# A change to a kernel

A Trainium2 kernel in raw Bass. Each change is traced through the code before it is run; then its result is given, and at the end why.

## The inputs

The reference program's inputs, by name, type and shape:

~~~text
x: float32 [128, 64, 384]
adj: float32 [128, 64, 64]
L0_gnn_Wl: float32 [2, 384, 384]
L0_gnn_bl: float32 [2, 384]
L0_gnn_Ws: float32 [2, 384, 384]
L0_gnn_bs: float32 [2, 384]
L0_gnn_Wr: float32 [2, 384, 384]
L0_gnn_br: float32 [2, 384]
L0_gnn_ln_w: float32 [2, 384]
L0_gnn_ln_b: float32 [2, 384]
L1_gnn_W_left: float32 [384, 384]
L1_gnn_b_left: float32 [384]
L1_gnn_W_self: float32 [384, 384]
L1_gnn_b_self: float32 [384]
L1_gnn_W_right: float32 [384, 384]
L1_gnn_b_right: float32 [384]
L1_gnn_gamma: float32 [384]
L1_gnn_beta: float32 [384]
~~~

## The kernel

This version passes the check below. Parts that the changes do not touch are left out, as marked.

~~~python
import concourse.bass as bass
from concourse import mybir
from contextlib import ExitStack
F32 = mybir.dt.float32
F32R = mybir.dt.float32r
ALU = mybir.AluOpType
ACT = mybir.ActivationFunctionType
AX = mybir.AxisListType
P = 128
NODES = 64
D = 384
CH = D // P
DX = D + 2
TILES = 64
PAIRS = TILES // 2
PHASES = 3
STEPS = PHASES * PAIRS
SCALE = float(D) ** -0.5
LN_EPS = 1e-5
GNN_EPS = 1e-12
GUARD = 1e-10
WARM_UP = 3
HI, LO = 0, 1
LEFT, RIGHT, SELF = 0, 1, 2
ROW_GAMMA, ROW_BETA, ROW_LEFT, ROW_RIGHT, ROW_SELF = range(5)
PIECES = 3 * CH
Q = 32
QUARTERS = P // Q
RUN = 2 * CH * Q
PASSES = ((HI, HI), (HI, LO), (LO, HI))
HALVES = (slice(0, NODES), slice(NODES, P))
class Step:
    def __init__(self, phase, half, parity):
        self.half, self.parity = half, parity
        self.n = 2 * half + parity
        self.phase = self.n // PAIRS if isinstance(half, int) else phase
        self.g = self.n - PAIRS * self.phase
        self.bounded = self.phase != 1
        self.normal = self.n - (PAIRS if self.phase == 2 else 0)
    def before_bounded(self):
        return self.normal if self.bounded else PAIRS
    def ahead(self, k):
        parity = self.parity + k
        return Step(self.phase, self.half + parity // 2, parity % 2)
    def exists(self):
        return not isinstance(self.n, int) or 0 <= self.n < STEPS
    def tile(self, k):
        return 2 * self.n + k
    def slot(self, k):
        return bass.ds(2 * self.g + k, 1)
def at_least(eng, sem, value):
    if not isinstance(value, int) or value > 0:
        eng.wait_ge(sem, value)
PIECES_IN = {1: 2, PAIRS - 4: 1, PAIRS - 3: 2, PAIRS - 2: 2, PAIRS - 1: 2}
def pieces_of(s):
    if not isinstance(s.n, int) or s.phase + 1 == PHASES or s.g not in PIECES_IN:
        return []
    first = sum(count for g, count in PIECES_IN.items() if g < s.g)
    return [(s.phase + 1, first + i) for i in range(PIECES_IN[s.g])]
def walk(eng, body):
    for phase in range(PHASES):
        first, last = phase * PAIRS // 2, (phase + 1) * PAIRS // 2 - 1
        body(Step(phase, first, 0))
        body(Step(phase, first, 1))
        with eng.Fori(first + 1, last - 1) as half:
            body(Step(phase, half, 0))
            body(Step(phase, half, 1))
        for half in (last - 1, last):
            body(Step(phase, half, 0))
            body(Step(phase, half, 1))
def adj_gnn_program(nc, x, adj, weights, vectors, identity, triangles, out):
    x_pairs = x.rearrange("(g k p) d -> g p k d", k=2, p=P)
    out_pairs = out.rearrange("(g k p) d -> g p k d", k=2, p=P)
    squares = nc.dram_tensor("squares", (2, P, QUARTERS, RUN), F32, kind="Internal").ap()
    ctx = ExitStack()
    with ctx:
        def sb(name, shape, dt=F32):
            return ctx.enter_context(nc.sbuf_tensor(name, shape, dt))
        def bank(name):
            return ctx.enter_context(nc.psum_tensor(name, [P, 512], F32))
        def sem(name):
            return ctx.enter_context(nc.semaphore(name))
# ... lines 83 to 86 left out
        ident_r = sb("ident_r", [P, P], F32R)
        tri = sb("tri", [P, 5, NODES])
        nodes = sb("nodes", [P, 2 * D])
        turned = sb("turned", [P, QUARTERS, RUN])
        node_t = sb("node_t", [P, 2, 2, CH, 2, P], F32R)
        side_parts = sb("side_parts", [P, 2, 2, DX], F32R)
        score = sb("score", [P, 2, NODES])
        edge = sb("edge", [P, 2, NODES])
        cross = sb("cross", [P, 2, P], F32R)
        own_edge = sb("own_edge", [P, 2, NODES])
        edge_block = sb("edge_block", [P, 2, 2, P])
        attn_t = sb("attn_t", [P, 2, 2, 2, P], F32R)
        adj_in = sb("adj_in", [P, 2, NODES])
        context = sb("context", [P, 2, D])
        row_max = sb("row_max", [P, 2], F32R)
        max_bias = sb("max_bias", [P, 2])
        max_diag = sb("max_diag", [P, 2, NODES], F32R)
        same_graph = sb("same_graph", [P, P], F32R)
        total = sb("total", [P, 2, 2])
# ... lines 106 to 119 left out
        ident = ident_r[:, :].bitcast(F32)
        first_raw = rows[:, TILES - PIECES:TILES]
        side_bank = [[bank("left_bank0"), bank("left_bank1")], [bank("right_bank0"), bank("right_bank1")]]
        context_bank = [bank("context_bank0"), bank("context_bank1")]
        score_bank = bank("score_bank")
        edge_bank = bank("edge_bank")
        first_bank = [edge_bank, score_bank]
        max_rows = edge_bank[:, 0:2 * NODES].rearrange("p (k i) -> p k i", k=2)
        score_copy = cross[:, :, 0:NODES]
        scores4 = score_bank[:, :].rearrange("p (k a j) -> p k a j", k=2, a=2)
        source = nodes[:, :].rearrange("p (k d) -> p k d", k=2)
        source_blocks = nodes[:, :].rearrange("p (n q y) -> p q n y", q=QUARTERS, y=Q)
        moved = nodes[:, :].rearrange("p (a e) -> p a e", a=QUARTERS)
        moved_rows = nodes[:, :].rearrange("p (a n r) -> p n a r", a=QUARTERS, r=Q)
        identity_in = sem("identity_in")
        triangles_in = sem("triangles_in")
        piece_in = [sem("piece_in0"), sem("piece_in1")]
        bias_rows_in = [sem("bias_rows_in0"), sem("bias_rows_in1")]
        norm_rows_in = [sem("norm_rows_in0"), sem("norm_rows_in1")]
# ... lines 139 to 157 left out
        squares_out = sem("squares_out")
        nodes_in = sem("nodes_in")
        first_moved = sem("first_moved")
        first_rounded = sem("first_rounded")
        node_hi = sem("node_hi")
        node_lo = sem("node_lo")
        scored = sem("scored")
        cross_copied = sem("cross_copied")
        cross_turned = sem("cross_turned")
        score_summed = sem("score_summed")
        max_done = sem("max_done")
        max_placed = sem("max_placed")
        max_bias_done = sem("max_bias_done")
        max_spread = sem("max_spread")
        total_done = sem("total_done")
        shift_done = sem("shift_done")
        exp_done = sem("exp_done")
        edge_done = sem("edge_done")
        own_done = sem("own_done")
# ... lines 177 to 198 left out
        def vector_row(phase, v, extra=0):
            return vector_rows[:, phase % 2, v * D:(v + 1) * D + extra]
        def node_rows(s, part):
            return node_t[:, s.parity, :, :, part].rearrange("p k c (a r) -> p (k c) a r", r=Q)
        def piece_part(phase, i, part):
            return weight[:, phase % 2, i // CH, i % CH, part]
        block = ctx.enter_context(nc.Block())
        @block.sync
        def _(sp):
            def load_x(s):
                at_least(sp, in_stats_done, 2 * s.n - 2)
                sp.dma_start(rows[:, bass.ds(2 * s.g, 2), :],
                             x_pairs[bass.ds(s.g, 1)].rearrange("g p k d -> p (g k) d")).then_inc(x_in[s.parity], 16)
            def load_residual(s):
                at_least(sp, post_done, s.tile(0) - 2)
                sp.dma_start(rows[:, bass.ds(2 * s.g, 2), :],
                             x_pairs[bass.ds(s.g, 1)].rearrange("g p k d -> p (g k) d")).then_inc(residual_in[s.parity], 16)
            def load_adj(s):
                at_least(sp, edge_done, s.n)
                sp.dma_start(adj_in[:, :, :], adj[:, bass.ds(2 * s.g, 2), :]).then_inc(adj_arrived, 16)
            def load_piece(phase, i):
                n = (phase - 1) * PIECES + i
                at_least(sp, piece_lo, n - 1)
                sp.dma_start(piece[:, n % 2], weights[phase, i]).then_inc(piece_in[n % 2], 16)
            def load_bias_rows(phase):
                if phase > 1:
                    for side in (LEFT, RIGHT):
                        sp.wait_ge(side_seeded[side], 2 * PAIRS * (phase - 1))
                    sp.wait_ge(self_seeded, 2 * PAIRS * (phase - 1))
                sp.dma_start(vector_rows[:, phase % 2, ROW_LEFT * D:(ROW_SELF + 1) * D].rearrange("p (v d) -> p v d", d=D),
                             vectors[phase, ROW_LEFT:ROW_SELF + 1].partition_broadcast(P)).then_inc(bias_rows_in[phase % 2], 16)
            def load_norm_rows(phase):
                if phase > 1:
                    sp.wait_ge(post_done, 2 * PAIRS * (phase - 1))
                sp.dma_start(vector_rows[:, phase % 2, ROW_GAMMA * D:(ROW_BETA + 1) * D].rearrange("p (v d) -> p v d", d=D),
                             vectors[phase, ROW_GAMMA:ROW_BETA + 1].partition_broadcast(P)).then_inc(norm_rows_in[phase % 2], 16)
            def store(s):
                at_least(sp, post_done, s.tile(2))
                sp.dma_start(out_pairs[bass.ds(s.g, 1)].rearrange("g p k d -> p (g k) d"), rows[:, bass.ds(2 * s.g, 2), :])\
                  .then_inc(out_written[s.parity], 16)
            def write_squares(s):
                sp.dma_start(squares[s.parity], turned[:, :, :]).then_inc(squares_out, 16)
            def read_squares(s):
                for q in range(QUARTERS):
                    sp.dma_start(moved[q * Q:(q + 1) * Q], squares[s.parity].rearrange("(a y) q e -> q y a e", y=Q)[q])\
                      .then_inc(nodes_in, 16)
            def body(s):
                prev, nxt, after, third, fourth = s.ahead(-1), s.ahead(1), s.ahead(2), s.ahead(3), s.ahead(4)
                if fourth.exists() and fourth.phase == 0:
                    load_x(fourth)
                if nxt.exists():
                    load_adj(nxt)
                for phase, i in pieces_of(s):
                    load_piece(phase, i)
                if s.phase == 1:
                    load_residual(s)
                if isinstance(s.n, int) and s.g == PAIRS - 3 and s.phase + 1 < PHASES:
                    load_bias_rows(s.phase + 1)
                    load_norm_rows(s.phase + 1)
                if third.exists():
                    sp.wait_ge(nodes_turned, third.n - 1)
                elif after.exists():
                    sp.wait_ge(node_lo, after.n)
                    sp.wait_ge(squares_out, 16 * (after.n - 1))
                if after.exists():
                    read_squares(after)
                if third.exists():
                    write_squares(third)
                if prev.exists() and prev.phase == 2:
                    store(prev)
            def load_first(w):
                sp.dma_start(first_raw[:, w * CH:(w + 1) * CH], weights[0, w * CH:(w + 1) * CH].rearrange("c p e -> p c e"))\
                  .then_inc(first_in[w], 16)
            def load_first_bias(w):
                sp.dma_start(vector_row(0, ROW_LEFT + w), vectors[0, ROW_LEFT + w].partition_broadcast(P)).then_inc(first_bias_in[w], 16)
# ... lines 274 to 290 left out
            for k in range(2):
                sp.wait_ge(post_done, final.tile(k) + 1)
                sp.dma_start(out_pairs[final.g, :, k], rows[:, 2 * final.g + k]).then_inc(out_written[final.parity], 16)
            sp.wait_ge(out_written[0], 16 * PAIRS // 2)
            sp.wait_ge(out_written[1], 16 * (PAIRS // 2 + 1))
        @block.tensor
        def _(pe):
            def transpose_first(s):
                at_least(pe, score_summed, 2 * s.n)
                for k in range(2):
                    pe.wait_ge(source_ready, s.tile(k) + 1)
                    for c in range(CH):
                        mm = nc.tensor.transpose(first_bank[k][:, c * P:(c + 1) * P], source[:, k, c * P:(c + 1) * P], ident)
                    mm.then_inc(first_moved, 1)
            def scores(s):
                pe.wait_ge(node_hi, s.n + 1)
                pe.wait_ge(node_lo, s.n + 1)
                at_least(pe, score_summed, 2 * s.n)
                for k in range(2):
                    for c in range(CH):
                        t = node_t[:, s.parity, k, c].rearrange("p a r -> p (a r)")
                        mm = nc.tensor.matmul(score_bank[:, k * 256:(k + 1) * 256], t[:, 0:P], t,
                                              start=(k == 0 and c == 0), stop=(c == CH - 1), skip_group_check=True)
                mm.then_inc(scored, 1)
            def turn_cross(s):
                pe.wait_ge(cross_copied, s.n + 1)
                for k in range(2):
                    mm = nc.tensor.matmul(score_bank[:, k * 256:k * 256 + P], cross[:, k], ident_r[:, :],
                                          start=False, stop=True, skip_group_check=True)
                mm.then_inc(cross_turned, 1)
            def spread_max(s):
                pe.wait_ge(max_placed, s.n + 1 - PAIRS)
                nc.tensor.matmul(edge_bank[:, 0:2 * NODES], same_graph[:, :], max_diag[:, :, :].rearrange("p k i -> p (k i)"),
                                 start=True, stop=True).then_inc(max_spread, 1)
            def project(s, k, w, bank, done, within=None):
                for c in range(CH):
                    if c == CH - 1 and within is not None:
                        within()
                    for a, b in PASSES:
                        mm = nc.tensor.matmul(bank[:, 0:D], node_t[:, s.parity, k, c, a], weight[:, s.phase % 2, w, c, b],
                                              start=False, stop=(c, a) == (CH - 1, LO), skip_group_check=True)
                        if (c, a) == (CH - 1, LO):
                            mm.then_inc(done, 1)
            def weights_split(s, k, w):
                if isinstance(s.n, int) and s.g == 0 and k == 0:
                    if s.phase == 0:
                        pe.wait_ge(first_lo[w], CH)
                    else:
                        pe.wait_ge(piece_lo, (s.phase - 1) * PIECES + (w + 1) * CH)
            def project_side(s, k, side, within=None):
                pe.wait_ge(node_hi, s.n + 1)
                pe.wait_ge(node_lo, s.n + 1)
                pe.wait_ge(side_seeded[side], s.tile(k) + 1)
                weights_split(s, k, side)
                project(s, k, side, side_bank[side][k], side_product[side], within=within)
            def project_self(s, k):
                pe.wait_ge(self_seeded, s.tile(k) + 1)
                weights_split(s, k, SELF)
                project(s, k, SELF, context_bank[k], self_product)
            def weigh(s, k):
                pe.wait_ge(attn_hi, s.n + 1)
                pe.wait_ge(attn_lo, s.n + 1)
                pe.wait_ge(self_scaled, s.tile(k) + 1)
                for side in (RIGHT, LEFT):
                    pe.wait_ge(side_hi[side], s.tile(k) + 1)
                    pe.wait_ge(side_lo[side], s.tile(k) + 1)
                    for a, b in PASSES:
                        mm = nc.tensor.matmul(context_bank[k][:, 0:DX], attn_t[:, a, k, 1 - side], side_parts[:, side, b],
                                              start=False, stop=(side == LEFT and a == LO), skip_group_check=True)
                mm.then_inc(context_product, 1)
            def body(s):
                prev, nxt = s.ahead(-1), s.ahead(1)
                project_side(s, 0, RIGHT)
                if prev.exists():
                    weigh(prev, 1)
                project_side(s, 0, LEFT)
                if isinstance(s.n, int) and s.n == 0:
                    transpose_first(nxt)
                project_self(s, 0)
                if nxt.exists():
                    scores(nxt)
                project_side(s, 1, RIGHT)
                if nxt.exists():
                    turn_cross(nxt)
                weigh(s, 0)
                project_side(s, 1, LEFT, within=(lambda: spread_max(nxt)) if nxt.exists() and not nxt.bounded else None)
                project_self(s, 1)
            def open_bank(bank):
                return nc.tensor.matmul(bank[:, :], edge_block[:, 0, 0],
                                        edge_block[:, :, :, :].rearrange("p k u r -> p (k u r)"), start=True, stop=True)
            pe.wait_ge(consts_set, 1)
            for k in range(2):
                open_bank(side_bank[RIGHT][k])
                open_bank(side_bank[LEFT][k])
                mm = open_bank(context_bank[k])
            mm.then_inc(banks_open, 1)
            pe.wait_ge(ident_rounded, 1)
            start = Step(0, 0, 0)
            transpose_first(start)
            scores(start)
            open_bank(edge_bank)
            turn_cross(start)
            walk(pe, body)
            weigh(Step(2, STEPS // 2 - 1, 1), 1)
        @block.scalar
        def _(act):
            def fill_source(s, k):
                if isinstance(s.n, int) and s.n in (1, 2):
                    act.wait_ge(first_moved, 2 * s.n)
                elif isinstance(s.n, int) and s.n == 3:
                    act.wait_ge(nodes_turned, 1)
                elif not isinstance(s.n, int) or s.n > 3:
                    act.wait_ge(node_lo, s.n - 1)
                if s.phase == 1:
                    nc.scalar.activation(source[:, k:k + 1], rows[:, s.slot(k)], ACT.Relu).then_inc(source_ready, 1)
                else:
                    act.wait_ge(in_shift_done, s.normal + 1)
                    nc.scalar.activation(source[:, k:k + 1], rows[:, s.slot(k)], ACT.Relu, bias=in_shift[:, k:k + 1],
                                         scale=in_rstd[:, k:k + 1]).then_inc(source_ready, 1)
            def split_nodes(s):
                act.wait_ge(nodes_in, 16 * QUARTERS * (s.n - 1))
                nc.scalar.activation(node_rows(s, HI), moved_rows, ACT.Copy).then_inc(node_hi, 1)
            def split_first_nodes(s):
                for k in range(2):
                    act.wait_ge(first_moved, s.tile(k) + 1)
                    nc.scalar.activation(node_t[:, s.parity, k, :, HI], first_bank[k][:, 0:D].rearrange("p (c r) -> p c r", c=CH), ACT.Copy)\
                      .then_inc(first_rounded if k == 0 else node_hi, 1)
            def copy_cross(s):
                act.wait_ge(scored, s.n + 1)
                at_least(act, score_summed, 2 * s.n)
                nc.scalar.activation(cross[:, :, :], scores4[:, :, 1, :], ACT.Copy).then_inc(cross_copied, 1)
            def totals(s):
                act.wait_ge(max_bias_done, s.n + 1 - PAIRS)
                act.wait_ge(den_done, s.tile(0) - 2)
                for k in range(2):
                    nc.scalar.activation(score_copy[:, k], score[:, k], ACT.Exp, bias=max_bias[:, k:k + 1], scale=SCALE,
                                         accum_out=total[:, s.parity, k:k + 1]).then_inc(total_done, 1)
            def exponentials(s):
                if not s.bounded:
                    act.wait_ge(shift_done, s.n + 1 - PAIRS)
                    nc.scalar.activation(score[:, :, :], score[:, :, :], ACT.Exp, scale=SCALE).then_inc(exp_done, 2)
                    return
                act.wait_ge(score_summed, 2 * s.n + 2)
                at_least(act, den_done, s.tile(0) - 2)
                for k in range(2):
                    nc.scalar.activation(score[:, k], score[:, k], ACT.Exp, scale=SCALE,
                                         accum_out=total[:, s.parity, k:k + 1]).then_inc(exp_done, 1)
            def split_edges(s):
                act.wait_ge(blocks_placed, s.n + 1)
                at_least(act, context_product, s.tile(0))
                nc.scalar.activation(attn_t[:, HI].rearrange("p k u r -> p (k u r)"), edge_block[:, :, :, :].rearrange("p k u r -> p (k u r)"),
                                     ACT.Copy).then_inc(attn_hi, 1)
            def bias_row_here(s, k, w):
                if isinstance(s.n, int) and s.g == 0 and k == 0:
                    act.wait_ge(first_bias_in[w] if s.phase == 0 else bias_rows_in[s.phase % 2], 16)
            def seed_side(s, k, side):
                bias_row_here(s, k, side)
                at_least(act, side_lo[side], s.tile(k) - 1)
                nc.scalar.activation(side_bank[side][k][:, 0:D], vector_row(s.phase, ROW_LEFT + side), ACT.Copy)\
                  .then_inc(side_seeded[side], 1)
            def split_side(s, k, side):
                act.wait_ge(side_product[side], s.tile(k) + 1)
                at_least(act, context_product, s.tile(k))
                nc.scalar.activation(side_parts[:, side, HI, 0:D], side_bank[side][k][:, 0:D], ACT.Copy).then_inc(side_hi[side], 1)
            def seed_self(s, k):
                bias_row_here(s, k, SELF)
                at_least(act, centred, s.tile(k) - 1)
                nc.scalar.activation(context_bank[k][:, 0:DX], vector_row(s.phase, ROW_SELF, 2), ACT.Copy)\
                  .then_inc(self_seeded, 1)
            def scale_self(s, k):
                act.wait_ge(self_product, s.tile(k) + 1)
                act.wait_ge(diag_done, s.n + 1)
                nc.scalar.activation(context_bank[k][:, 0:DX], context_bank[k][:, 0:DX], ACT.Identity,
                                     scale=diag[:, s.parity, k:k + 1]).then_inc(self_scaled, 1)
            def split_piece(phase, i):
                n = (phase - 1) * PIECES + i
                act.wait_ge(piece_in[n % 2], 16 * (n // 2 + 1))
                nc.scalar.activation(piece_part(phase, i, HI), piece[:, n % 2], ACT.Copy).then_inc(piece_hi, 1)
            def split_first(w):
                act.wait_ge(first_in[w], 16)
                for i in range(w * CH, (w + 1) * CH):
                    nc.scalar.activation(piece_part(0, i, HI), first_raw[:, i], ACT.Copy).then_inc(first_hi[w], 1)
            def first_step(s):
                nxt, second, third = s.ahead(1), s.ahead(2), s.ahead(3)
                split_side(s, 0, RIGHT)
                seed_self(s, 0)
                split_first_nodes(nxt)
                split_side(s, 0, LEFT)
                split_edges(s)
                seed_side(s, 1, RIGHT)
                scale_self(s, 0)
                copy_cross(nxt)
                seed_side(s, 1, LEFT)
                fill_source(second, 0)
                fill_source(second, 1)
                split_side(s, 1, RIGHT)
                seed_self(s, 1)
                exponentials(nxt)
                seed_side(nxt, 0, RIGHT)
                fill_source(third, 0)
                fill_source(third, 1)
                split_side(s, 1, LEFT)
                seed_side(nxt, 0, LEFT)
                scale_self(s, 1)
            def body(s):
                if isinstance(s.n, int) and s.n == 0:
                    return first_step(s)
                nxt, third = s.ahead(1), s.ahead(3)
                pieces = pieces_of(s)
                if nxt.exists():
                    split_nodes(nxt)
                split_side(s, 0, RIGHT)
                seed_self(s, 0)
                if third.exists():
                    fill_source(third, 0)
                    fill_source(third, 1)
                if s.bounded:
                    split_edges(s)
                split_side(s, 0, LEFT)
                if not s.bounded:
                    split_edges(s)
                seed_side(s, 1, RIGHT)
                scale_self(s, 0)
                if nxt.exists():
                    copy_cross(nxt)
                seed_side(s, 1, LEFT)
                if len(pieces) > 0:
                    split_piece(*pieces[0])
                split_side(s, 1, RIGHT)
                seed_self(s, 1)
                if nxt.exists() and nxt.bounded:
                    exponentials(nxt)
                if nxt.exists() and not nxt.bounded:
                    totals(nxt)
                if nxt.exists():
                    seed_side(nxt, 0, RIGHT)
                split_side(s, 1, LEFT)
                if nxt.exists() and not nxt.bounded:
                    exponentials(nxt)
                if len(pieces) > 1:
                    split_piece(*pieces[1])
                if nxt.exists():
                    seed_side(nxt, 0, LEFT)
                scale_self(s, 1)
            act.wait_ge(identity_in, 16)
            nc.scalar.activation(ident_r[:, :], context[:, 0, 0:P], ACT.Copy).then_inc(ident_rounded, 1)
            start = Step(0, 0, 0)
            fill_source(start, 0)
# ... lines 539 to 545 left out
            split_first(LEFT)
            fill_source(start.ahead(1), 0)
            fill_source(start.ahead(1), 1)
            exponentials(start)
            split_first(SELF)
            walk(act, body)
        @block.vector
        def _(dve):
            def input_stats(s, k):
                if s.phase == 0:
                    dve.wait_ge(x_in[s.parity], 16 * (s.half + 1))
                at_least(dve, in_rstd_done, s.normal)
                nc.vector.bn_stats(in_stats[:, k], rows[:, s.slot(k)]).then_inc(in_stats_raw, 1)
            def gather_input(s, k):
                dve.wait_ge(in_stats_raw, 2 * s.normal + k + 1)
                nc.vector.memset(gate[:, k:k + 1], 0.0)
                nc.vector.bn_aggr(in_moments[:, k], in_stats[:, k]).then_inc(in_stats_done, 1)
            def input_shift(s):
                dve.wait_ge(in_rstd_done, s.normal + 1)
                at_least(dve, source_ready, s.tile(0))
                nc.vector.scalar_tensor_tensor(in_shift[:, :], in_moments[:, :, 0], -1.0, in_rstd[:, :],
                                               ALU.mult, ALU.mult).then_inc(in_shift_done, 1)
            def turn_nodes(s):
                dve.wait_ge(source_ready, s.tile(2))
                at_least(dve, squares_out, 16 * (s.n - 2))
                nc.vector.transpose(turned[:, :, :], source_blocks).then_inc(nodes_turned, 1)
            def split_nodes(s):
                dve.wait_ge(node_hi, s.n + 1)
                nc.vector.tensor_tensor(node_rows(s, LO), moved_rows, node_rows(s, HI).bitcast(F32), ALU.subtract).then_inc(node_lo, 1)
            def split_first_nodes(s):
                for k in range(2):
                    if k == 0:
                        dve.wait_ge(first_rounded, s.n + 1)
                    else:
                        dve.wait_ge(node_hi, s.n + 1)
                    mm = nc.vector.tensor_tensor(node_t[:, s.parity, k, :, LO],
                                                 first_bank[k][:, 0:D].rearrange("p (c r) -> p c r", c=CH),
                                                 node_t[:, s.parity, k, :, HI].bitcast(F32), ALU.subtract)
                mm.then_inc(node_lo, 1)
            def sum_scores(s):
                dve.wait_ge(cross_turned, s.n + 1)
                for h, half in enumerate(HALVES):
                    nc.vector.tensor_tensor(score[half], scores4[half, :, 0, h * NODES:(h + 1) * NODES],
                                            cross[half, :, h * NODES:(h + 1) * NODES].bitcast(F32),
                                            ALU.add).then_inc(score_summed, 1)
            def row_maximum(s):
                dve.wait_ge(score_summed, 2 * s.n + 2)
                nc.vector.tensor_reduce(row_max[:, :], score[:, :, :], op=ALU.max, axis=AX.X).then_inc(max_done, 1)
            def place_max(s):
                dve.wait_ge(max_done, s.n + 1 - PAIRS)
                nc.vector.tensor_tensor(max_diag[:, :, :], tri[:, 4:5, :].to_broadcast([P, 2, NODES]),
                                        row_max[:, :].bitcast(F32).unsqueeze(2).to_broadcast([P, 2, NODES]), ALU.mult).then_inc(max_placed, 1)
                nc.vector.scalar_tensor_tensor(max_bias[:, :], row_max[:, :].bitcast(F32), 2 * SCALE, minus_half[:, :],
                                               ALU.mult, ALU.mult).then_inc(max_bias_done, 1)
            def shift_scores(s):
                dve.wait_ge(max_spread, s.n + 1 - PAIRS)
                dve.wait_ge(total_done, 2 * (s.n + 1 - PAIRS))
                nc.vector.tensor_tensor(score[:, :, :], score[:, :, :], max_rows, ALU.subtract).then_inc(shift_done, 1)
            def mask_edges(s):
                dve.wait_ge(exp_done, 2 * s.n + 2)
                dve.wait_ge(adj_arrived, 16 * (s.n + 1))
                at_least(dve, blocks_placed, s.n)
                at_least(dve, own_done, s.n)
                nc.vector.tensor_tensor(edge[:, :, :], score[:, :, :], adj_in[:, :, :], ALU.mult).then_inc(edge_done, 1)
            def denominator(s, k):
                dve.wait_ge(context_product, s.tile(k) + 1)
                dve.wait_ge(exp_done, 2 * s.n + 2)
                at_least(dve, den_sq_done, s.n)
                nc.vector.scalar_tensor_tensor(den[:, k:k + 1], total[:, s.parity, k:k + 1], GUARD, context_bank[k][:, D:D + 1],
                                               ALU.mult, ALU.add).then_inc(den_done, 1)
            def diagonal(s):
                dve.wait_ge(own_done, s.n + 1)
                nc.vector.tensor_reduce(diag[:, s.parity], own_edge[:, :, :], op=ALU.add, axis=AX.X).then_inc(diag_done, 1)
            def squared_denominator(s):
                dve.wait_ge(den_done, s.tile(2))
                at_least(dve, spread_done, s.n)
                nc.vector.tensor_tensor(den_sq[:, :], den[:, :], den[:, :], ALU.mult).then_inc(den_sq_done, 1)
            def split_first(w):
                for i in range(CH):
                    dve.wait_ge(first_hi[w], i + 1)
                    nc.vector.tensor_tensor(piece_part(0, w * CH + i, LO), first_raw[:, w * CH + i],
                                            piece_part(0, w * CH + i, HI).bitcast(F32), ALU.subtract).then_inc(first_lo[w], 1)
            def split_edges(s):
                dve.wait_ge(attn_hi, s.n + 1)
                nc.vector.tensor_tensor(attn_t[:, LO].rearrange("p k u r -> p (k u r)"),
                                        edge_block[:, :, :, :].rearrange("p k u r -> p (k u r)"),
                                        attn_t[:, HI].rearrange("p k u r -> p (k u r)").bitcast(F32),
                                        ALU.subtract).then_inc(attn_lo, 1)
            def split_side(s, k, side):
                dve.wait_ge(side_hi[side], s.tile(k) + 1)
                nc.vector.tensor_tensor(side_parts[:, side, LO, 0:D], side_bank[side][k][:, 0:D],
                                        side_parts[:, side, HI, 0:D].bitcast(F32), ALU.subtract).then_inc(side_lo[side], 1)
            def context_stats(s, k):
                dve.wait_ge(context_product, s.tile(k) + 1)
                nc.vector.bn_stats(stats[:, k], context_bank[k][:, 0:D]).then_inc(stats_done, 1)
            def gather_moments(s, k):
                dve.wait_ge(stats_done, s.tile(k) + 1)
                nc.vector.memset(gate[:, 2 + k:3 + k], 0.0)
                nc.vector.bn_aggr(moments[:, k], stats[:, k]).then_inc(moments_done, 1)
            def spreads(s):
                dve.wait_ge(moments_done, s.tile(2))
                dve.wait_ge(den_sq_done, s.n + 1)
                nc.vector.scalar_tensor_tensor(spread[:, :], den_sq[:, :], GNN_EPS, moments[:, :, 1],
                                               ALU.mult, ALU.add).then_inc(spread_done, 1)
            def centre(s, k):
                if isinstance(s.n, int) and s.g == 0:
                    dve.wait_ge(norm_rows_in[s.phase % 2], 16 * (s.phase // 2 + 1))
                dve.wait_ge(moments_done, s.tile(k) + 1)
                at_least(dve, post_done, s.tile(k) - 1)
                nc.vector.scalar_tensor_tensor(context[:, k], context_bank[k][:, 0:D], moments[:, k, 0:1],
                                               vector_row(s.phase, ROW_GAMMA),
                                               ALU.subtract, ALU.mult).then_inc(centred, 1)
            def norm(s, k):
                dve.wait_ge(rstd_done, s.n + 1)
                dve.wait_ge(centred, s.tile(k) + 1)
                to, done = (rows[:, s.slot(k)], post_done) if s.phase == 0 else (context[:, k:k + 1], normed)
                nc.vector.scalar_tensor_tensor(to, context[:, k:k + 1], rstd[:, k:k + 1],
                                               vector_row(s.phase, ROW_BETA).unsqueeze(1),
                                               ALU.mult, ALU.add).then_inc(done, 1)
            def residual(s, k):
                dve.wait_ge(normed, s.tile(k) + 1 - 2 * PAIRS)
                if s.phase == 1:
                    dve.wait_ge(residual_in[s.parity], 16 * (s.half + 1 - PAIRS // 2))
                nc.vector.scalar_tensor_tensor(rows[:, s.slot(k)], context[:, k:k + 1], 0.0, rows[:, s.slot(k)], ALU.max, ALU.add).then_inc(post_done, 1)
            def gather_stats(s):
                for k in range(2):
                    input_stats(s, k)
                    gather_input(s, k)
            def first_step(s):
                nxt, second, third, fourth = s.ahead(1), s.ahead(2), s.ahead(3), s.ahead(4)
                diagonal(s)
                split_first_nodes(nxt)
                split_side(s, 0, RIGHT)
                gather_stats(second)
                split_side(s, 0, LEFT)
                split_edges(s)
                input_shift(second)
                sum_scores(nxt)
                turn_nodes(second)
                split_side(s, 1, RIGHT)
                gather_stats(third)
                context_stats(s, 0)
                denominator(s, 0)
                mask_edges(nxt)
                input_shift(third)
                gather_moments(s, 0)
                turn_nodes(third)
                centre(s, 0)
                split_side(s, 1, LEFT)
                gather_stats(fourth)
                input_shift(fourth)
            def body(s):
                if isinstance(s.n, int) and s.n == 0:
                    return first_step(s)
                prev, nxt, third, fourth = s.ahead(-1), s.ahead(1), s.ahead(3), s.ahead(4)
                diagonal(s)
                if nxt.exists():
                    split_nodes(nxt)
                if prev.exists():
                    context_stats(prev, 1)
                    denominator(prev, 1)
                split_side(s, 0, RIGHT)
                if prev.exists():
                    gather_moments(prev, 1)
                    squared_denominator(prev)
                    spreads(prev)
                if third.exists():
                    turn_nodes(third)
                split_side(s, 0, LEFT)
                split_edges(s)
                if prev.exists():
                    centre(prev, 1)
                if fourth.exists() and fourth.bounded:
                    input_stats(fourth, 0)
                    input_stats(fourth, 1)
                if prev.exists():
                    norm(prev, 0)
                if nxt.exists():
                    sum_scores(nxt)
                if nxt.exists() and not nxt.bounded:
                    row_maximum(nxt)
                    place_max(nxt)
                if fourth.exists() and fourth.bounded:
                    gather_input(fourth, 0)
                    gather_input(fourth, 1)
                if prev.exists() and prev.phase > 0:
                    residual(prev, 0)
                split_side(s, 1, RIGHT)
                if prev.exists():
                    norm(prev, 1)
                context_stats(s, 0)
                denominator(s, 0)
                if nxt.exists() and nxt.bounded:
                    mask_edges(nxt)
                gather_moments(s, 0)
                if fourth.exists() and fourth.bounded:
                    input_shift(fourth)
                if nxt.exists() and not nxt.bounded:
                    shift_scores(nxt)
                if prev.exists() and prev.phase > 0:
                    residual(prev, 1)
                centre(s, 0)
                if nxt.exists() and not nxt.bounded:
                    mask_edges(nxt)
                split_side(s, 1, LEFT)
            start = Step(0, 0, 0)
            nc.vector.memset(edge_block[:, :, :, :], 0.0)
            for h, half in enumerate(HALVES):
                nc.vector.memset(same_graph[half, half].bitcast(F32), 1.0)
                nc.vector.memset(same_graph[half, HALVES[1 - h]].bitcast(F32), 0.0)
            nc.vector.memset(side_parts[:, :, HI, D:D + 1].bitcast(F32), 1.0)
            nc.vector.memset(side_parts[:, :, LO, D:D + 1].bitcast(F32), 0.0)
# ... lines 758 to 760 left out
            nc.vector.memset(minus_half[:, :], -0.5)
            nc.vector.memset(ln_eps[:, :], LN_EPS).then_inc(consts_set, 1)
            gather_stats(start)
            input_shift(start)
            gather_stats(start.ahead(1))
            split_first_nodes(start)
            input_shift(start.ahead(1))
            split_first(RIGHT)
            split_first(LEFT)
            sum_scores(start)
            mask_edges(start)
            split_first(SELF)
            walk(dve, body)
            final = Step(2, STEPS // 2 - 1, 1)
            context_stats(final, 1)
            denominator(final, 1)
            gather_moments(final, 1)
            squared_denominator(final)
            spreads(final)
            centre(final, 1)
            for k in range(2):
                norm(final, k)
                residual(final, k)
        @block.gpsimd
        def _(pool):
            def input_rstd(s):
                pool.wait_ge(in_stats_done, 2 * s.normal + 2)
                at_least(pool, source_ready, s.tile(0))
                nc.gpsimd.tensor_tensor(in_spread[:, :], in_moments[:, :, 1], ln_eps[:, :], ALU.add).then_inc(in_spread_done, 1)
                pool.wait_ge(in_spread_done, s.normal + 1)
                nc.gpsimd.tensor_tensor(in_rstd[:, :], in_spread[:, :], minus_half[:, :], ALU.pow).then_inc(in_rstd_done, 1)
            def output_rstd(s):
                pool.wait_ge(spread_done, s.n + 1)
                nc.gpsimd.tensor_tensor(rstd[:, :], spread[:, :], minus_half[:, :], ALU.pow).then_inc(rstd_done, 1)
            def place_edges(s):
                pool.wait_ge(edge_done, s.n + 1)
                at_least(pool, diag_done, s.n)
                nc.gpsimd.tensor_tensor(own_edge[:, :, :], edge[:, :, :], tri[:, 4:5, :].to_broadcast([P, 2, NODES]), ALU.mult)\
                  .then_inc(own_done, 1)
                at_least(pool, attn_lo, s.n)
                nc.gpsimd.tensor_tensor(edge_block[:, :, :, :].rearrange("p k u (h j) -> p k (u h) j", h=2),
                                        edge[:, :, :].unsqueeze(2).to_broadcast([P, 2, 4, NODES]),
                                        tri[:, 0:4, :].unsqueeze(1).to_broadcast([P, 2, 4, NODES]), ALU.mult).then_inc(blocks_placed, 1)
            def split_piece(phase, i):
                n = (phase - 1) * PIECES + i
                pool.wait_ge(piece_hi, n + 1)
                nc.gpsimd.tensor_tensor(piece_part(phase, i, LO), piece[:, n % 2], piece_part(phase, i, HI).bitcast(F32),
                                        ALU.subtract).then_inc(piece_lo, 1)
            def first_step(s):
                input_rstd(s.ahead(2))
                input_rstd(s.ahead(3))
                place_edges(s.ahead(1))
                input_rstd(s.ahead(4))
            def body(s):
                if isinstance(s.n, int) and s.n == 0:
                    return first_step(s)
                prev, nxt, fourth = s.ahead(-1), s.ahead(1), s.ahead(4)
                pieces = pieces_of(s)
                if prev.exists():
                    output_rstd(prev)
                if fourth.exists() and fourth.bounded:
                    input_rstd(fourth)
                if len(pieces) > 0:
                    split_piece(*pieces[0])
                if len(pieces) > 1:
                    split_piece(*pieces[1])
                if nxt.exists():
                    place_edges(nxt)
            pool.wait_ge(consts_set, 1)
            start = Step(0, 0, 0)
            input_rstd(start)
            input_rstd(start.ahead(1))
            pool.wait_ge(triangles_in, 16)
            place_edges(start)
            walk(pool, body)
            output_rstd(Step(2, STEPS // 2 - 1, 1))
def kernel(**inputs):
    import numpy as np
    import concourse.bacc as bacc
    from concourse.bass_utils import run_bass_kernel_spmd
    given = {name: np.asarray(value) for name, value in inputs.items()}
    def layer(kind, name):
        return [given["L0_gnn_" + kind[0]][0], given["L0_gnn_" + kind[0]][1], given["L1_gnn_" + kind[1]]][name]
    matrices = [[layer(kind, n) for kind in (("Wl", "W_left"), ("Wr", "W_right"), ("Ws", "W_self"))] for n in range(PHASES)]
    rows = [[layer(kind, n) for kind in (("ln_w", "gamma"), ("ln_b", "beta"), ("bl", "b_left"), ("br", "b_right"), ("bs", "b_self"))]
            for n in range(PHASES)]
    below = np.tril(np.ones((NODES, NODES), np.float32), -1)
    empty = np.zeros_like(below)
    own = np.eye(NODES, dtype=np.float32)
    triangles = [np.stack(t, axis=1) for t in ([below.T, empty, below, empty, own], [empty, below.T, empty, below, own])]
    arrays = {
        "x": np.ascontiguousarray(given["x"].reshape(TILES * P, D)),
        "adj": np.ascontiguousarray(given["adj"].transpose(0, 2, 1).reshape(TILES, P, NODES).transpose(1, 0, 2)),
        "weights": np.ascontiguousarray(np.stack([np.stack([m.T.reshape(CH, P, D) for m in ms]) for ms in matrices])
                                        .reshape(PHASES, 3 * CH, P, D)),
# ... lines 856 to 860 left out
    aps = [nc.dram_tensor(name, a.shape, mybir.dt.from_np(a.dtype), kind="ExternalInput").ap() for name, a in arrays.items()]
    out = nc.dram_tensor("out", (TILES * P, D), F32, kind="ExternalOutput").ap()
    adj_gnn_program(nc, *aps, out)
    result = run_bass_kernel_spmd(nc, [arrays], core_ids=[0])
    return result.results[0]["out"].reshape(TILES * P // NODES, NODES, D)
~~~

## The check

Each version is built for the chip and then run in the instruction-level simulator with its race detector on. The run must end, and the outputs must be finite and agree with the reference within bounds. A version can fail by a data race, a semaphore race, a deadlock, NaN or inf, wrong values, a read of memory that it has not written, or a refusal by the build. The simulator fills memory that was never written with NaN and refuses most reads of bytes that still belong to an earlier tile.

## Change 1, to the kernel above

~~~diff
--- before.py
+++ after.py
@@ -36,6 +36,7 @@
         self.phase = self.n // PAIRS if isinstance(half, int) else phase
         self.g = self.n - PAIRS * self.phase
         self.bounded = self.phase != 1
+        self.squared = self.phase == 0
         self.normal = self.n - (PAIRS if self.phase == 2 else 0)
     def before_bounded(self):
         return self.normal if self.bounded else PAIRS
@@ -126,6 +127,8 @@
         first_bank = [edge_bank, score_bank]
         max_rows = edge_bank[:, 0:2 * NODES].rearrange("p (k i) -> p k i", k=2)
         score_copy = cross[:, :, 0:NODES]
+        cross_upper = cross[:, 0, :].rearrange("p (k j) -> p k j", k=2)
+        cross_lower = own_edge[:, :, :]
         scores4 = score_bank[:, :].rearrange("p (k a j) -> p k a j", k=2, a=2)
         source = nodes[:, :].rearrange("p (k d) -> p k d", k=2)
         source_blocks = nodes[:, :].rearrange("p (n q y) -> p q n y", q=QUARTERS, y=Q)
@@ -164,6 +167,9 @@
         scored = sem("scored")
         cross_copied = sem("cross_copied")
         cross_turned = sem("cross_turned")
+        squares_turned = sem("squares_turned")
+        lower_turned = sem("lower_turned")
+        cross_added = sem("cross_added")
         score_summed = sem("score_summed")
         max_done = sem("max_done")
         max_placed = sem("max_placed")
@@ -313,7 +319,7 @@
                                               start=(k == 0 and c == 0), stop=(c == CH - 1), skip_group_check=True)
                 mm.then_inc(scored, 1)
             def turn_cross(s):
-                pe.wait_ge(cross_copied, s.n + 1)
+                pe.wait_ge(cross_copied, 2 * s.n + 2)
                 for k in range(2):
                     mm = nc.tensor.matmul(score_bank[:, k * 256:k * 256 + P], cross[:, k], ident_r[:, :],
                                           start=False, stop=True, skip_group_check=True)
@@ -370,7 +376,7 @@
                 if nxt.exists():
                     scores(nxt)
                 project_side(s, 1, RIGHT)
-                if nxt.exists():
+                if nxt.exists() and not nxt.squared:
                     turn_cross(nxt)
                 weigh(s, 0)
                 project_side(s, 1, LEFT, within=(lambda: spread_max(nxt)) if nxt.exists() and not nxt.bounded else None)
@@ -388,8 +394,6 @@
             start = Step(0, 0, 0)
             transpose_first(start)
             scores(start)
-            open_bank(edge_bank)
-            turn_cross(start)
             walk(pe, body)
             weigh(Step(2, STEPS // 2 - 1, 1), 1)
         @block.scalar
@@ -418,7 +422,11 @@
             def copy_cross(s):
                 act.wait_ge(scored, s.n + 1)
                 at_least(act, score_summed, 2 * s.n)
-                nc.scalar.activation(cross[:, :, :], scores4[:, :, 1, :], ACT.Copy).then_inc(cross_copied, 1)
+                if not s.squared:
+                    nc.scalar.activation(cross[:, :, :], scores4[:, :, 1, :], ACT.Copy).then_inc(cross_copied, 2)
+                    return
+                for h, half in enumerate(HALVES):
+                    nc.scalar.activation(cross_upper[half], scores4[half, :, 1, h * NODES:(h + 1) * NODES], ACT.Copy).then_inc(cross_copied, 1)
             def totals(s):
                 act.wait_ge(max_bias_done, s.n + 1 - PAIRS)
                 act.wait_ge(den_done, s.tile(0) - 2)
@@ -582,12 +590,26 @@
                                                  first_bank[k][:, 0:D].rearrange("p (c r) -> p c r", c=CH),
                                                  node_t[:, s.parity, k, :, HI].bitcast(F32), ALU.subtract)
                 mm.then_inc(node_lo, 1)
+            def turn_cross(s):
+                dve.wait_ge(cross_copied, 2 * s.n + 2)
+                for h, half in enumerate(HALVES):
+                    mm = nc.vector.transpose(cross_lower[half], scores4[half, :, 1, h * NODES:(h + 1) * NODES])
+                mm.then_inc(squares_turned, 1)
+                dve.wait_ge(squares_turned, s.n + 1)
+                for q in range(QUARTERS):
+                    to, side, at = q ^ 1, q % 2, q // 2 * NODES
+                    mm = nc.vector.transpose(cross_lower[to * Q:(to + 1) * Q, :, side * Q:(side + 1) * Q],
+                                             scores4[q * Q:(q + 1) * Q, :, 1, at + (1 - side) * Q:at + (2 - side) * Q])
+                mm.then_inc(lower_turned, 1)
             def sum_scores(s):
-                dve.wait_ge(cross_turned, s.n + 1)
+                if s.squared:
+                    dve.wait_ge(cross_added, s.n + 1)
+                else:
+                    dve.wait_ge(cross_turned, s.n + 1 - PAIRS)
                 for h, half in enumerate(HALVES):
+                    other = cross_lower[half] if s.squared else cross[half, :, h * NODES:(h + 1) * NODES].bitcast(F32)
                     nc.vector.tensor_tensor(score[half], scores4[half, :, 0, h * NODES:(h + 1) * NODES],
-                                            cross[half, :, h * NODES:(h + 1) * NODES].bitcast(F32),
-                                            ALU.add).then_inc(score_summed, 1)
+                                            other, ALU.add).then_inc(score_summed, 1)
             def row_maximum(s):
                 dve.wait_ge(score_summed, 2 * s.n + 2)
                 nc.vector.tensor_reduce(row_max[:, :], score[:, :, :], op=ALU.max, axis=AX.X).then_inc(max_done, 1)
@@ -680,8 +702,9 @@
                 split_side(s, 0, LEFT)
                 split_edges(s)
                 input_shift(second)
+                turn_cross(nxt)
+                turn_nodes(second)
                 sum_scores(nxt)
-                turn_nodes(second)
                 split_side(s, 1, RIGHT)
                 gather_stats(third)
                 context_stats(s, 0)
@@ -720,7 +743,9 @@
                     input_stats(fourth, 1)
                 if prev.exists():
                     norm(prev, 0)
-                if nxt.exists():
+                if nxt.exists() and nxt.squared:
+                    turn_cross(nxt)
+                if nxt.exists() and not nxt.squared:
                     sum_scores(nxt)
                 if nxt.exists() and not nxt.bounded:
                     row_maximum(nxt)
@@ -731,6 +756,8 @@
                 if prev.exists() and prev.phase > 0:
                     residual(prev, 0)
                 split_side(s, 1, RIGHT)
+                if nxt.exists() and nxt.squared:
+                    sum_scores(nxt)
                 if prev.exists():
                     norm(prev, 1)
                 context_stats(s, 0)
@@ -767,6 +794,7 @@
             input_shift(start.ahead(1))
             split_first(RIGHT)
             split_first(LEFT)
+            turn_cross(start)
             sum_scores(start)
             mask_edges(start)
             split_first(SELF)
@@ -789,6 +817,9 @@
                 nc.gpsimd.tensor_tensor(in_spread[:, :], in_moments[:, :, 1], ln_eps[:, :], ALU.add).then_inc(in_spread_done, 1)
                 pool.wait_ge(in_spread_done, s.normal + 1)
                 nc.gpsimd.tensor_tensor(in_rstd[:, :], in_spread[:, :], minus_half[:, :], ALU.pow).then_inc(in_rstd_done, 1)
+            def add_cross(s):
+                pool.wait_ge(lower_turned, s.n + 1)
+                nc.gpsimd.tensor_tensor(cross_lower, cross_lower, cross_upper.bitcast(F32), ALU.add).then_inc(cross_added, 1)
             def output_rstd(s):
                 pool.wait_ge(spread_done, s.n + 1)
                 nc.gpsimd.tensor_tensor(rstd[:, :], spread[:, :], minus_half[:, :], ALU.pow).then_inc(rstd_done, 1)
@@ -809,6 +840,7 @@
             def first_step(s):
                 input_rstd(s.ahead(2))
                 input_rstd(s.ahead(3))
+                add_cross(s.ahead(1))
                 place_edges(s.ahead(1))
                 input_rstd(s.ahead(4))
             def body(s):
@@ -820,6 +852,8 @@
                     output_rstd(prev)
                 if fourth.exists() and fourth.bounded:
                     input_rstd(fourth)
+                if nxt.exists() and nxt.squared:
+                    add_cross(nxt)
                 if len(pieces) > 0:
                     split_piece(*pieces[0])
                 if len(pieces) > 1:
@@ -831,6 +865,7 @@
             input_rstd(start)
             input_rstd(start.ahead(1))
             pool.wait_ge(triangles_in, 16)
+            add_cross(start)
             place_edges(start)
             walk(pool, body)
             output_rstd(Step(2, STEPS // 2 - 1, 1))
~~~

### Trace

1. Hunks in diff order.
   - `Step.squared` is true for phase 0.
   - `cross_upper` views `cross[:, 0, :]` as [128, 2, 64]. `cross_lower` is all of `own_edge`, [128, 2, 64] F32.
   - New semaphores are `squares_turned`, `lower_turned` and `cross_added`.
   - PE `turn_cross` waits `cross_copied` at 2n+2 and is skipped for squared steps. `open_bank(edge_bank)` and `turn_cross(start)` are removed.
   - ACT `copy_cross` makes two half copies (+1 each) in phase 0, or one copy (+2) later.
   - DVE `turn_cross` is new: 2 + 4 transposes from `score_bank` into `own_edge`.
   - `sum_scores` waits `cross_added` in phase 0 and `cross_turned` at n+1-32 later.
   - DVE `first_step`, `body` and start are reordered.
   - Pool `add_cross` is new, and is placed in start, `first_step` and `body`.

2. Counts of `cross_copied`. Step 0 brings it to 2, step 31 to 64, and step 32 adds 2 for 66. PE at n=32 waits 2*32+2 = 66, and at n=95 waits 192 = 96*2. `cross_turned` is first raised at n=32, and DVE then waits 32+1-32 = 1; at n=95 it waits 64. The counts agree.

3. Does the transposed half have the right geometry? The first two transposes turn each 32x32 block in place, so diagonal blocks are right and off-diagonal ones are not. For q=0: `to`=1, `side`=0, source partitions 0-31, columns 32-63, destination partitions 32-63, columns 0-31. That is block (0,1) moved to (1,0). For q=3: `to`=2, `side`=1, `at`=64, source columns 64-95, destination partitions 64-95, columns 32-63. That is block (1,0) moved to (0,1) of the lower graph. The overwrite is ordered by `dve.wait_ge(squares_turned, s.n + 1)`. Values come out as C + C^T, as the identity matmul gave.

4. Operand legality. The transposes read PSUM on VectorE and write SBUF, both allowed by the Trainium skill's page "PSUM — Partial Sum Buffer". Start partitions are 0/32/64/96. `add_cross` on Pool touches `own_edge` and `cross`, both SBUF, so the ban on GpSimd in PSUM is respected.

5. Who holds `own_edge` before DVE overwrites it? `place_edges(s)` writes it and `diagonal(s)` reads it after `dve.wait_ge(own_done, s.n + 1)`. Later in `body(s)`, `gather_moments(prev, 1)` waits `stats_done`, raised by a DVE instruction after `diagonal(s)`, so the read is finished on a FIFO engine. In `first_step`, the `in_stats_raw` wait in `gather_stats(second)` does the same. The next Pool write in `place_edges(nxt)` waits `edge_done`, which follows `sum_scores(nxt)`. Ordered.

6. Is `cross` safe from an early copy? `copy_cross(s)` waits `score_summed` at 2n, and that sum waited `cross_added` at n, so the Pool read is over. `add_cross(s)` reaches ACT's write through `lower_turned`, whose transposes waited for `cross_copied`. `score_bank` is rewritten by PE only after `score_summed` 2n. No bank overlap appears.

7. Does removing `open_bank(edge_bank)` lose needed bits? `spread_max` uses `start=True`, and the other writers of that bank are transposes. Nothing there accumulates on old data.

8. The prologue. Pool: `input_rstd(start)` waits `in_stats_done` 2, `input_rstd(start.ahead(1))` waits 4, then `add_cross(start)` waits `lower_turned` 1. DVE runs `gather_stats(start)` (2) and `gather_stats(start.ahead(1))` (4) before `turn_cross(start)` and `sum_scores(start)`, which waits `cross_added` 1. The ACT call of `copy_cross(start)` lies in left-out lines. The printed order lets Pool reach `add_cross(start)`.

9. A middle body, s=10. Pool runs `output_rstd(9)`, `input_rstd(14)`, `add_cross(11)`. `input_rstd(14)` waits `in_stats_done` 30. DVE runs `turn_cross(11)`, then `gather_input(14, 0)` and `(14, 1)` bringing 30, then `split_side(10, 1, RIGHT)`, then `sum_scores(11)`. The statistics come before the wait on `cross_added` 12, so this order holds. At s=30 and s=29 the `fourth` step is unbounded and skipped on both engines.

10. With pieces, s=1 or s=29: Pool's `split_piece` stands after `add_cross(nxt)`, so ACT's second piece, behind `exponentials(nxt)`, cannot block the sum. No cycle there.

11. `first_step`, s=0, asks the same question with a different order. Pool:
   - `input_rstd(s.ahead(2))` waits `in_stats_done` 2*2+2 = 6.
   - `input_rstd(s.ahead(3))` waits `pool.wait_ge(in_stats_done, 2 * s.normal + 2)` = 8.
   - `add_cross(s.ahead(1))` then raises `cross_added` to 2.

   DVE: `gather_stats(second)` brings 6, then `split_side(s, 0, LEFT)`, `split_edges(s)`, `input_shift(second)`, `turn_cross(nxt)`, `turn_nodes(second)`, `sum_scores(nxt)`, `split_side(s, 1, RIGHT)`, and only then `gather_stats(third)`.

12. Values at that point. `in_stats_done` is raised only by `gather_input`, twice per step: steps 0, 1 and 2 give 6. DVE sits in `sum_scores(nxt)` at `dve.wait_ge(cross_added, s.n + 1)`, value 2, while the semaphore stands at 1 from the start step. The raise to 2 is behind Pool's wait for 8. The seventh and eighth increments are in `gather_stats(third)`, behind DVE's wait.

13. Could another path break it? `cross_added` is raised only by `add_cross`, and Pool's program meets `input_rstd(third)` first. A sequencer cannot pass its own wait. Before the change, `sum_scores(nxt)` waited on PE's `cross_turned`, which needed no Pool work queued behind the third step's statistics, so the order was harmless. The left-out DVE lines 758-760 lie among constant memsets before `gather_stats(start)`; the printed `first_step` is complete.

14. Weighing. Geometry, counts, buffer reuse and the steady loop all hold. The cycle of steps 11-12 involves no timing: DVE waits for Pool's `cross_added` 2 and Pool waits for DVE's `in_stats_done` 8, on every schedule, in the very first walked step. The forecast is that the kernel stops there before any output is stored.

Verdict before the run: it deadlocks (chance of passing: 3 in 100).

### Result

The version deadlocked.

~~~text
DeadlockException: Deadlock detected!
simulate(): machine quiescent with 31 timeline(s) still parked — deadlock:
  core 0 I-3332: parked on SemWait { wait: SyncWait { sync_type: semaphore, id: 150, ant_name: Some("score_summed"), wait_mode: sem_ge_imm, wait_value: Some(4), wait_reg: None }, receive_overhead_ns: 8 }
  core 0 I-4869: parked on SemWait { wait: SyncWait { sync_type: semaphore, id: 149, ant_name: Some("cross_added"), wait_mode: sem_ge_imm, wait_value: Some(2), wait_reg: None }, receive_overhead_ns: 7 }
  core 0 I-676: parked on SemWait { wait: SyncWait { sync_type: semaphore, id: 170, ant_name: Some("right_seeded"), wait_mode: sem_ge_imm, wait_value: Some(3), wait_reg: None }, receive_overhead_ns: 29 }
[cut]
~~~

## Trying a fix

Steps 11 and 12 found it: I-4869, `cross_added` 2, is DVE in `sum_scores(nxt)`. I-3332, `score_summed` 4, is ACT's `exponentials(nxt)` behind it; I-676, `right_seeded` 3, is PE awaiting ACT's later seed. Pool's line is cut. `add_cross` must precede `input_rstd(s.ahead(3))`.

~~~diff
--- before.py
+++ after.py
@@ -840,6 +840,6 @@
             def first_step(s):
                 input_rstd(s.ahead(2))
+                add_cross(s.ahead(1))
                 input_rstd(s.ahead(3))
-                add_cross(s.ahead(1))
                 place_edges(s.ahead(1))
                 input_rstd(s.ahead(4))
~~~

Pool now needs only `in_stats_done` 6 and `lower_turned` 2 before raising `cross_added` to 2, and DVE supplies both before `sum_scores(nxt)`. `input_rstd(s.ahead(2))` must stay first, since `input_shift(second)` precedes `turn_cross(nxt)`. No count changes. The remaining risk is a fault never reached before: a race on `own_edge`, or the later bodies and the switch to phase 1. Their waits, recounted, hold, so passing is likely. Chance of passing: 88 in 100.

The patched version passed the check.

The pass confirms that the cycle is gone and that no race or wrong value shows behind it in the simulator; the patched version was not run on a chip. The patch cures the fault by reordering two Pool calls and keeps the whole change. It gives up only `input_rstd` of the third step ahead of `add_cross`. "needs only" leaves out `source_ready` 4, for which `input_rstd(s.ahead(2))` also waits; it is raised by ACT's `fill_source(start.ahead(1), k)` calls before the walk. "must precede" is too strong: `gather_stats(third)` ahead of `sum_scores(nxt)` on DVE would also break the cycle.

## Why change 1 failed

The deciding rule comes from the code: each engine's program meets its waits in order, and each of the two waits stands before the other's increment. A chip would be harmed too, since the Trainium skill's page "Debugging Trainium Hangs" lists an unsatisfiable set of semaphore waits as a cause of hangs.

The trace in hindsight. The forecast was right. Steps 11 and 12 decided it, and both hold when recounted. Step 8 rested on a left-out `copy_cross(start)` call; the stall at `cross_added` 2 rather than 1 shows that the prologue got through. The patched version keeps the transposes, the reuse of `own_edge` and the removal of `open_bank(edge_bank)`, so its pass settles the doubts of steps 3, 5, 6 and 7 for the simulator only.

To carry over. When a change routes a value through another engine, place the new call in that engine's special first step as well as in its loop body, and check that no wait ahead of it needs, directly or through another engine, an increment that stands behind the consumer's own new wait.
